# A change to a kernel

A Trainium2 kernel in Tile for eight cores. Each change is traced through the code before it is run; then its result is given, and at the end why.

## The inputs

From the reference program:

~~~python
kernel_name = 'mk_seq_preln_d1_jaxref_r8_923712'
_drawn_inputs = setup_float32
def setup_float32(seed: int=0):
    np.random.seed(seed)
    _w = jnp.asarray
    def _L0_attn_setup():
        import jax, jax.numpy as jnp
        import numpy as np
        D_MODEL = 128
        D_STATE = 16
        D_CONV = 4
        EXPAND = 2
        D_INNER = EXPAND * D_MODEL
        DT_RANK = (D_MODEL + 15) // 16
        BATCH = 2
        SEQLEN = 256
        key = jax.random.key(0)
        ks = jax.random.split(key, 8)
        s = lambda k, shape, scale: jax.random.normal(k, shape, dtype=jnp.float32) * scale
        return {'x': s(ks[0], (BATCH, SEQLEN, D_MODEL), 1.0), 'W_in': s(ks[1], (D_MODEL, 2 * D_INNER), D_MODEL ** (-0.5)), 'conv_w': s(ks[2], (D_INNER, 1, D_CONV), 0.3), 'conv_b': jnp.zeros((D_INNER,), dtype=jnp.float32), 'W_x': s(ks[3], (D_INNER, DT_RANK + 2 * D_STATE), D_INNER ** (-0.5)), 'W_dt': s(ks[4], (DT_RANK, D_INNER), 2.0 * DT_RANK ** (-0.5)), 'b_dt': s(ks[5], (D_INNER,), 0.1), 'A_log': jnp.log(jnp.tile(jnp.arange(1, D_STATE + 1, dtype=jnp.float32), (D_INNER, 1))), 'D': jnp.ones((D_INNER,), dtype=jnp.float32), 'W_out': s(ks[6], (D_INNER, D_MODEL), D_INNER ** (-0.5))}
    _L0_attn_in = _L0_attn_setup()
    def _L0_ffn_setup():
        import jax, jax.numpy as jnp
        import numpy as np
        B, T, C = (4, 256, 128)
        E, FF, TOPK = (8, 256, 2)
        key = jax.random.key(0)
        k1, k2, k3, k4 = jax.random.split(key, 4)
        s_in = 1.0 / np.sqrt(C)
        s_ff = 1.0 / np.sqrt(FF)
        return {'x': jax.random.normal(k1, (B, T, C), dtype=jnp.float32), 'gate_w': jax.random.normal(k2, (E, C), dtype=jnp.float32) * s_in, 'w1': jax.random.normal(k3, (E, FF, C), dtype=jnp.float32) * s_in, 'w2': jax.random.normal(k4, (E, C, FF), dtype=jnp.float32) * s_ff}
    _L0_ffn_in = _L0_ffn_setup()
    _d = {'L0_attn_x': _L0_attn_in['x'], 'L0_attn_W_in': _L0_attn_in['W_in'], 'L0_attn_conv_w': _L0_attn_in['conv_w'], 'L0_attn_conv_b': _L0_attn_in['conv_b'], 'L0_attn_W_x': _L0_attn_in['W_x'], 'L0_attn_W_dt': _L0_attn_in['W_dt'], 'L0_attn_b_dt': _L0_attn_in['b_dt'], 'L0_attn_A_log': _L0_attn_in['A_log'], 'L0_attn_D': _L0_attn_in['D'], 'L0_attn_W_out': _L0_attn_in['W_out'], 'L0_ffn_gate_w': _L0_ffn_in['gate_w'], 'L0_ffn_w1': _L0_ffn_in['w1'], 'L0_ffn_w2': _L0_ffn_in['w2']}
    _x0 = _d['L0_attn_x']
    _d['L0_attn_x'] = jax.random.normal(jax.random.fold_in(jax.random.key(0), 1), (32, 256, 128), dtype=_x0.dtype)
    del _x0
    return _d
def setup_float32(seed=0):
    import zlib
    import numpy as np
    out = dict(_drawn_inputs(seed))
    spreads = {'L0_attn_conv_b': (0.0, 0.1), 'L0_attn_D': (1.0, 0.2)}
    factors = {'L0_attn_b_dt': 3.332}
    for name, (base, spread) in spreads.items():
        noise = np.random.default_rng([zlib.crc32(name.encode()), seed]).standard_normal(out[name].shape)
        drawn = base * np.exp(spread * noise) if base else spread * noise
        out[name] = jnp.asarray(drawn.astype(out[name].dtype))
    for name, factor in factors.items():
        out[name] = (out[name] * factor).astype(out[name].dtype)
    return out
def setup_inputs():
    return {k: jnp.asarray(v).astype(jnp.bfloat16) for k, v in setup_float32(0).items()}
~~~

## The kernel

This version passes the check below.

~~~python
import concourse.bass as bass
import concourse.tile as tile
from concourse import mybir
from contextlib import ExitStack
F32 = mybir.dt.float32
BF = mybir.dt.bfloat16
AF = mybir.ActivationFunctionType
ALU = mybir.AluOpType
ET = mybir.EngineType
PSUM = bass.MemoryType.PSUM
NE = 8
NS = 16
UNITS = [(0, 2), (2, 1), (3, 1)]
def tok(ap, j):
    base = (j // 2) * 256
    return ap[:, base + j % 2:base + 256:2]
def input_shard_spec():
    return {"L0_attn_x": (("core_a", "core_b", "hbm"), None, None)}
def kernel(tc, ins, outs):
    nc = tc.nc
    out = outs[0]
    x_d = ins["L0_attn_x"]
    groups = [list(range(8))]
    nu = len(UNITS)
    with ExitStack() as es:
        cp = es.enter_context(tc.sbuf_pool(name="const", bufs=1))
        hp = es.enter_context(tc.sbuf_pool(name="head", bufs=2))
        wp = es.enter_context(tc.sbuf_pool(name="work", bufs=2))
        dp = es.enter_context(tc.tile_pool(name="dscr", bufs=1, space=bass.MemoryType.DRAM))
        pb = es.enter_context(tc.tile_pool(name="pb", bufs=3, space=PSUM))
        py = es.enter_context(tc.tile_pool(name="py", bufs=2, space=PSUM))
        pm = es.enter_context(tc.tile_pool(name="pm", bufs=3, space=PSUM))
        x_sb = {}
        for u, (s0, ns) in enumerate(UNITS):
            x_sb[u] = cp.tile([128, 2 * ns, 128], BF, name=f"x{u}")
        def load_x(u, eng):
            s0, ns = UNITS[u]
            eng.dma_start(out=x_sb[u][:].rearrange("p (s j) c -> p s (j c)", j=2),
                          in_=x_d[s0:s0 + ns, :, :].rearrange("s (p j) c -> p s (j c)", j=2))
        load_x(0, nc.sync)
        cwr = cp.tile([128, 256, 4], BF, name="cwr")
        nc.scalar.dma_start(out=cwr[:], in_=ins["L0_attn_conv_w"][:, :, :].rearrange("d o k -> (o d k)").partition_broadcast(128).rearrange("p (d k) -> p d k", k=4))
        w_in = cp.tile([128, 512], BF, name="w_in")
        nc.sync.dma_start(out=w_in[:], in_=ins["L0_attn_W_in"][:, :])
        a_log = cp.tile([128, 2, NS], BF, name="a_log")
        nc.scalar.dma_start(out=a_log[:], in_=ins["L0_attn_A_log"][:, :].rearrange("(j p) n -> p j n", p=128))
        smb = cp.tile([6, 128], BF, name="smb")
        for i, k in enumerate(["L0_attn_conv_b", "L0_attn_b_dt", "L0_attn_D"]):
            nc.sync.dma_start(out=smb[2 * i:2 * i + 2, :], in_=ins[k][:].rearrange("(j p) -> j p", p=128))
        w_x = cp.tile([128, 2, 40], BF, name="w_x")
        nc.sync.dma_start(out=w_x[:], in_=ins["L0_attn_W_x"][:, :].rearrange("(j p) n -> p j n", p=128))
        w_dt = cp.tile([8, 256], BF, name="w_dt")
        nc.sync.dma_start(out=w_dt[:], in_=ins["L0_attn_W_dt"][:, :])
        load_x(1, nc.sync)
        load_x(2, nc.sync)
        w_out = cp.tile([128, 2, 128], BF, name="w_out")
        nc.sync.dma_start(out=w_out[:], in_=ins["L0_attn_W_out"][:, :].rearrange("(j p) c -> p j c", p=128))
        gw = cp.tile([8, 128], BF, name="gw")
        nc.sync.dma_start(out=gw[:], in_=ins["L0_ffn_gate_w"][:, :])
        w1 = cp.tile([128, NE, 2, 128], BF, name="w1")
        w2 = cp.tile([128, NE, 256], BF, name="w2")
        ones = cp.tile([128, 128], BF, name="ones")
        nc.vector.memset(ones[:], 1.0)
        ident = cp.tile([128, 128], BF, name="ident")
        nc.gpsimd.affine_select(out=ident[:], in_=ones[:], pattern=[[1, 128]], compare_op=ALU.is_equal,
                                fill=0.0, base=0, channel_multiplier=-1)
        mhalf = cp.tile([128, 4], F32, name="mhalf")
        nc.vector.memset(mhalf[:], -0.5)
        eps = cp.tile([128, 1], F32, name="eps")
        nc.vector.memset(eps[:], 1e-5)
        sm = cp.tile([128, 3, 2], F32, name="sm")
        negA = cp.tile([128, 2, NS], F32, name="negA")
        expA = cp.tile([128, 2, NS], F32, name="expA")
        wk = [cp.tile([128, 4, 128], BF, name=f"wk{i}") for i in range(2)]
        dD = cp.tile([128, 2, 128], BF, name="dD")
        gT = cp.tile([128, 8], BF, name="gT")
        w1T = cp.tile([128, NE, 256], BF, name="w1T")
        w2T = cp.tile([128, NE, 2, 128], BF, name="w2T")
        S = {}
        for u, (s0, ns) in enumerate(UNITS):
            S[u] = dict(ntt=2 * ns, T=256 * ns, ns=ns, s0=s0, G=2 // ns)
        def ln_stats(u, src, tag, on_act):
            ntt = S[u]["ntt"]
            st = wp.tile([128, ntt, 6], F32, name="st", tag="st" + tag)
            mv = wp.tile([128, ntt, 2], F32, name="mv", tag="mv" + tag)
            for j in range(ntt):
                nc.vector.bn_stats(out=st[:, j, :], in_=src[:, j, :])
            for j in range(ntt):
                nc.vector.bn_aggr(out=mv[:, j, :], in_=st[:, j, :])
            rs = wp.tile([128, ntt], F32, name="rstd", tag="rstd" + tag)
            if on_act:
                nc.scalar.activation(out=rs[:], in_=mv[:, :, 1], func=AF.Ln, bias=eps[:])
                nc.scalar.activation(out=rs[:], in_=rs[:], func=AF.Exp, scale=-0.5)
            else:
                nc.vector.tensor_scalar(out=rs[:], in0=mv[:, :, 1], scalar1=1e-5, scalar2=None, op0=ALU.add)
                nc.gpsimd.tensor_tensor(out=rs[:], in0=rs[:], in1=mhalf[:, 0:ntt], op=ALU.pow)
            return mv, rs
        def ln_apply(u, src, dst, mv, rs):
            for j in range(S[u]["ntt"]):
                nc.vector.tensor_scalar(out=dst[:, j, :], in0=src[:, j, :], scalar1=mv[:, j, 0:1],
                                        scalar2=rs[:, j:j + 1], op0=ALU.subtract, op1=ALU.mult)
        def head_a(u):
            d = S[u]
            ntt, ns = d["ntt"], d["ns"]
            mv, rs = ln_stats(u, x_sb[u], "a", u == 0)
            yield
            yield
            xln = hp.tile([128, ntt, 128], BF, name="xln", tag="xln", bufs=1)
            ln_apply(u, x_sb[u], xln, mv, rs)
            yield
            xT = hp.tile([128, ns, 260], BF, name="xT")
            nc.gpsimd.memset(xT[:, :, 0:4], 0.0)
            ps = pm.tile([128, ns, 256], BF, name="ps_t", tag="mm")
            for j in range(ntt):
                nc.tensor.transpose(ps[:, j // 2, (j % 2) * 128:(j % 2) * 128 + 128], xln[:, j, :], ident[:])
            yield
            nc.vector.tensor_copy(xT[:, :, 4:260].rearrange("p s (q j) -> p s j q", j=2), ps[:].rearrange("p s (j q) -> p s j q", j=2))
            d["xT"] = xT
        def head_u(u):
            d = S[u]
            ntt, T, ns, xT = d["ntt"], d["T"], d["ns"], d["xT"]
            uu = d["u"] = hp.tile([128, 2, T], BF, name=f"uu{u}", bufs=1)
            d["rs"] = hp.tile([128, 2, T], BF, name=f"rs{u}", bufs=1)
            for dt in range(2):
                ps = pm.tile([128, T], F32, name="ps_c", tag="mm")
                for k in range(4):
                    nc.tensor.matmul(ps[:].rearrange("p (s t) -> p s t", s=ns), lhsT=wk[dt][:, k, :],
                                     rhs=xT[:, :, 1 + k:257 + k], start=(k == 0), stop=(k == 3))
                nc.scalar.activation(out=uu[:, dt, :], in_=ps[:], func=AF.Silu, bias=sm[:, 0, dt:dt + 1])
                yield
        def head_r(u):
            d = S[u]
            T, ns = d["T"], d["ns"]
            for dt in range(2):
                ps = pm.tile([128, T], F32, name="ps_r", tag="mm")
                nc.tensor.matmul(ps[:].rearrange("p (s t) -> p s t", s=ns), lhsT=w_in[:, 256 + dt * 128:384 + dt * 128],
                                 rhs=d["xT"][:, :, 4:260], start=True, stop=True)
                nc.scalar.activation(out=d["rs"][:, dt, :], in_=ps[:], func=AF.Silu)
                yield
        def head_x(u):
            d = S[u]
            ntt, T, uu = d["ntt"], d["T"], d["u"]
            ps = pm.tile([40, T], F32, name="ps_x", tag="mm")
            for dt in range(2):
                nc.tensor.matmul(ps[:], lhsT=w_x[:, dt, :], rhs=uu[:, dt, :], start=(dt == 0), stop=(dt == 1))
            psb = pm.tile([128, ntt, NS], F32, name="ps_B", tag="mm")
            for j in range(ntt):
                for dt in range(2):
                    nc.tensor.matmul(psb[:, j, :], lhsT=tok(uu[:, dt, :], j), rhs=w_x[:, dt, 8:24],
                                     start=(dt == 0), stop=(dt == 1))
            yield
            dbc = d["dbc"] = hp.tile([40, T], BF, name="dbc")
            nc.vector.tensor_copy(dbc[:], ps[:])
            bt = d["bt"] = hp.tile([128, ntt, NS], BF, name="bt")
            nc.vector.tensor_copy(bt[:], psb[:])
            scr = dp.tile([NS, T], BF, name=f"scr{u}")
            nc.sync.dma_start(out=scr[:], in_=dbc[24:40, :])
            crep = d["crep"] = hp.tile([128, NS, T], BF, name=f"crep{u}", bufs=1)
            for q in range(4):
                nc.sync.dma_start(out=crep[:, 4 * q:4 * q + 4, :], in_=scr[4 * q:4 * q + 4, :].partition_broadcast(128))
            d["diag"] = hp.tile([128, ntt, NS, 128], BF, name=f"diag{u}", bufs=1)
            yield
        def head_d(u):
            d = S[u]
            T, dbc = d["T"], d["dbc"]
            dl = d["dl"] = hp.tile([128, 2, T], BF, name=f"dl{u}", bufs=1)
            for dt in range(2):
                ps = pm.tile([128, T], F32, name="ps_d", tag="mm")
                nc.tensor.matmul(ps[:], lhsT=w_dt[:, dt * 128:(dt + 1) * 128], rhs=dbc[0:8, :], start=True, stop=True)
                nc.scalar.activation(out=dl[:, dt, :], in_=ps[:], func=AF.Softplus, bias=sm[:, 1, dt:dt + 1])
                yield
        def head_e(u):
            d = S[u]
            ntt, T, ns, dl = d["ntt"], d["T"], d["ns"], d["dl"]
            du = hp.tile([128, 2, T], BF, name="du", tag="du", bufs=1)
            duT = d["duT"] = hp.tile([128, ntt, 256], BF, name=f"duT{u}", bufs=1)
            pst = pm.tile([128, ntt, 256], BF, name="ps_t2", tag="mm")
            for dt in range(2):
                nc.vector.tensor_tensor(out=du[:, dt, :], in0=dl[:, dt, :], in1=d["u"][:, dt, :], op=ALU.mult)
                for j in range(ntt):
                    nc.tensor.transpose(pst[:, j, dt * 128:(dt + 1) * 128], tok(du[:, dt, :], j), ident[:])
            for s in range(2):
                if s < ns:
                    nc.vector.memset(dl[:, :, s * 256:s * 256 + 1], 1e30)
            yield
            nc.vector.tensor_copy(duT[:], pst[:])
            d["yg"] = hp.tile([128, 2, T], BF, name="yg")
            yield
        load = dict(v=0.0, p=0.0)
        def diag(u, n0, n1):
            d = S[u]
            for j in range(d["ntt"]):
                nc.gpsimd.affine_select(out=d["diag"][:, j, n0:n1, :], in_=d["bt"][:, j, n0:n1, None].to_broadcast([128, n1 - n0, 128]),
                                        pattern=[[0, n1 - n0], [1, 128]], compare_op=ALU.is_equal, fill=0.0, base=0,
                                        channel_multiplier=-1)
                load["p"] += 0.1 + 0.12 * (n1 - n0)
                yield
        def diag_all(u, step):
            for n0 in range(0, NS, step):
                yield from diag(u, n0, n0 + step)
        STEPS = []
        for u in range(nu):
            for dt in range(2):
                for n in range(0, NS, S[u]["G"]):
                    STEPS.append((u, dt, n))
        NSTEP = len(STEPS)
        first = {u: min(i for i, s in enumerate(STEPS) if s[0] == u) for u in range(nu)}
        at_, bt_, ht_, hct, yt = {}, {}, {}, {}, {}
        eptr = [0]
        def exps_to(g):
            while eptr[0] < min(g, NSTEP) and "dl" in S[STEPS[eptr[0]][0]]:
                u, dt, n = STEPS[eptr[0]]
                d = S[u]
                T, G = d["T"], d["G"]
                a = wp.tile([128, G, T], F32, name="a", tag="a", bufs=16)
                for i in range(G):
                    nc.scalar.activation(out=a[:, i, :], in_=d["dl"][:, dt, :], func=AF.Exp, scale=negA[:, dt, n + i:n + i + 1])
                at_[eptr[0]] = a
                eptr[0] += 1
        def emit_b(g):
            if g >= NSTEP:
                return
            u, dt, n = STEPS[g]
            d = S[u]
            T, G = d["T"], d["G"]
            b = bt_[g] = pb.tile([128, 512], F32, name="b", tag="b")
            for i in range(G):
                for j in range(d["ntt"]):
                    nc.tensor.matmul(tok(b[:, i * T:(i + 1) * T], j), lhsT=d["duT"][:, j, dt * 128:(dt + 1) * 128],
                                     rhs=d["diag"][:, j, n + i, :], start=True, stop=True)
        def emit_scan(g):
            h = ht_[g] = wp.tile([128, 512], BF, name="h", tag="h", bufs=6)
            nc.vector.tensor_tensor_scan(out=h[:], data0=at_.pop(g)[:].rearrange("p g t -> p (g t)"), data1=bt_.pop(g)[:],
                                         initial=0.0, op0=ALU.mult, op1=ALU.add)
            load["v"] += 1.12
        def emit_hc(g):
            u, dt, n = STEPS[g]
            d = S[u]
            hc = hct[g] = wp.tile([128, 512], BF, name="hc", tag="hc", bufs=6)
            if load["p"] + 1.11 <= load["v"] + 1.5:
                eng = nc.gpsimd
                load["p"] += 1.11
            else:
                eng = nc.vector
                load["v"] += 0.34
            eng.tensor_tensor(out=hc[:], in0=ht_.pop(g)[:], in1=d["crep"][:, n:n + d["G"], :].rearrange("p g t -> p (g t)"), op=ALU.mult)
        def emit_y(g):
            u, dt, n = STEPS[g]
            d = S[u]
            T, G = d["T"], d["G"]
            if n == 0:
                yt[(u, dt)] = py.tile([128, T], F32, name="y", tag="y")
            y = yt[(u, dt)]
            hc = hct.pop(g)
            for i in range(G):
                nc.tensor.matmul(y[:], lhsT=ident[:], rhs=hc[:, i * T:(i + 1) * T], start=(n + i == 0), stop=False)
            if n + G == NS:
                nc.tensor.matmul(y[:], lhsT=dD[:, dt, :], rhs=d["u"][:, dt, :], start=False, stop=True)
        def emit_yg(g):
            u, dt, n = STEPS[g]
            d = S[u]
            if n + d["G"] == NS:
                nc.vector.tensor_tensor(out=d["yg"][:, dt, :], in0=yt.pop((u, dt))[:], in1=d["rs"][:, dt, :], op=ALU.mult)
                load["v"] += 0.6
        def tail_a(u):
            d = S[u]
            ntt, T = d["ntt"], d["T"]
            po = pm.tile([128, ntt, 128], F32, name="ps_o", tag="mm")
            for j in range(ntt):
                for dt in range(2):
                    nc.tensor.matmul(po[:, j, :], lhsT=tok(d["yg"][:, dt, :], j), rhs=w_out[:, dt, :],
                                     start=(dt == 0), stop=(dt == 1))
            yield
            x1 = d["x1"] = hp.tile([128, ntt, 128], F32, name="x1")
            nc.vector.tensor_tensor(out=x1[:], in0=po[:], in1=x_sb[u][:], op=ALU.add)
            mv, rs = ln_stats(u, x1, "b", False)
            load["v"] += 1.8
            yield
            yield
            xn = hp.tile([128, ntt, 128], BF, name="xn", tag="xln", bufs=1)
            ln_apply(u, x1, xn, mv, rs)
            load["v"] += 1.0
            yield
            ps = pm.tile([128, T], BF, name="ps_t3", tag="mm")
            for j in range(ntt):
                nc.tensor.transpose(ps[:, j * 128:(j + 1) * 128], xn[:, j, :], ident[:])
            yield
            xnT = d["xnT"] = hp.tile([128, T], BF, name="xnT")
            nc.vector.tensor_copy(xnT[:], ps[:])
            pr = pm.tile([128, ntt, NE], F32, name="ps_g", tag="mm")
            for j in range(ntt):
                nc.tensor.matmul(pr[:, j, :], lhsT=xnT[:, j * 128:(j + 1) * 128], rhs=gT[:], start=True, stop=True)
            yield
            sc = wp.tile([128, ntt, NE], F32, name="sc", tag="sc")
            nc.vector.tensor_copy(sc[:], pr[:])
            mx = wp.tile([128, ntt, 8], F32, name="mx", tag="mx")
            rp = wp.tile([128, ntt, 8], F32, name="rp", tag="rp")
            for j in range(ntt):
                nc.vector.max(out=mx[:, j, :], in_=sc[:, j, :])
            ms = wp.tile([128, ntt], F32, name="ms", tag="ms")
            nc.vector.tensor_tensor(out=ms[:], in0=mx[:, :, 0], in1=mx[:, :, 1], op=ALU.add)
            nc.vector.memset(mx[:, :, 2:8], 3e38)
            ex = wp.tile([128, ntt, NE], F32, name="ex", tag="ex")
            nc.vector.scalar_tensor_tensor(out=ex[:], in0=ms[:, :, None].to_broadcast([128, ntt, NE]), scalar=-0.5, in1=sc[:],
                                           op0=ALU.mult, op1=ALU.add)
            for j in range(ntt):
                nc.vector.match_replace(out=rp[:, j, :], in_to_replace=mx[:, j, :], in_values=sc[:, j, :], imm_value=-3e38)
            nc.vector.tensor_tensor(out=rp[:], in0=rp[:], in1=sc[:], op=ALU.not_equal)
            load["v"] += 2.0
            d.update(ex=ex, rp=rp)
            yield
        def gate(u):
            d = S[u]
            ex, rp = d["ex"], d["rp"]
            cw = d["cw"] = hp.tile([128, d["ntt"], NE], F32, name="cw")
            nc.scalar.activation(out=ex[:], in_=ex[:], func=AF.Tanh)
            yield
            nc.vector.tensor_scalar(out=ex[:], in0=ex[:], scalar1=0.5, scalar2=0.5, op0=ALU.mult, op1=ALU.add)
            nc.vector.tensor_tensor(out=cw[:], in0=ex[:], in1=rp[:], op=ALU.mult)
        def moe(u):
            d = S[u]
            ntt, T = d["ntt"], d["T"]
            acc = py.tile([128, ntt, 128], F32, name="acc", tag="y")
            gt = gate(u)
            next(gt)
            hs, pe, ye = {}, {}, {}
            for e in range(NE + 3):
                if e == 1:
                    for _ in gt:
                        pass
                if 2 <= e < NE + 2:
                    k = e - 2
                    ye[k] = wp.tile([128, ntt, 128], BF, name="ye", tag="ye", bufs=2)
                    nc.vector.tensor_tensor(out=ye[k][:], in0=pe.pop(k)[:], in1=d["cw"][:, :, k:k + 1].to_broadcast([128, ntt, 128]), op=ALU.mult)
                    load["v"] += 0.07 + 0.13 * ntt
                if 1 <= e < NE + 1:
                    k = e - 1
                    pe[k] = pm.tile([128, ntt, 128], F32, name="ps_e", tag="mm")
                    for j in range(ntt):
                        for f in range(2):
                            nc.tensor.matmul(pe[k][:, j, :], lhsT=hs[k][:, f, j * 128:(j + 1) * 128], rhs=w2T[:, k, f, :],
                                             start=(f == 0), stop=(f == 1))
                    hs.pop(k)
                if e < NE:
                    hs[e] = wp.tile([128, 2, T], BF, name="hs", tag="hs", bufs=3)
                    if T == 256:
                        ps = pm.tile([128, 2, T], F32, name="ps_h", tag="mm")
                        for f in range(2):
                            nc.tensor.matmul(ps[:, f, :], lhsT=w1T[:, e, f * 128:(f + 1) * 128], rhs=d["xnT"][:], start=True, stop=True)
                        nc.scalar.activation(out=hs[e][:], in_=ps[:], func=AF.Silu)
                    else:
                        for f in range(2):
                            ps = pm.tile([128, T], F32, name="ps_h", tag="mm")
                            nc.tensor.matmul(ps[:], lhsT=w1T[:, e, f * 128:(f + 1) * 128], rhs=d["xnT"][:], start=True, stop=True)
                            nc.scalar.activation(out=hs[e][:, f, :], in_=ps[:], func=AF.Silu)
                if e >= 3 or (e >= 2 and False):
                    k = e - 3
                    nc.tensor.matmul(acc[:], lhsT=ident[:], rhs=ye.pop(k)[:], start=(k == 0), stop=(k == NE - 1))
                yield
            ob = d["ob"] = hp.tile([128, ntt, 128], BF, name="ob")
            nc.vector.tensor_tensor(out=ob[:], in0=acc[:], in1=d["x1"][:], op=ALU.add)
            load["v"] += 0.6
        def send(u):
            d = S[u]
            ntt, ns, s0 = d["ntt"], d["ns"], d["s0"]
            ev = cp.tile([128, 8, ntt * 128], BF, name=f"ev{u}")
            ob = d["ob"]
            with tc.collective(replica_groups=groups, shared_outs=[ev[:]], sems=1) as cc:
                (rv,) = cc.sems
                cc.remote_dma_broadcast_einops(ev[:], ob[:].rearrange("p j c -> p (j c)"), remote_sem=rv, repeat="R p f -> S p R f")
                cc.wait_inc(rv, 16, acquire=[ev[:]])
            ov = out[:, :, :].rearrange("(r s) l c -> r s l c", r=8)
            for s in range(ns):
                nc.sync.dma_start(out=ov[:, s0 + s, :, :].rearrange("r (p j) c -> p r (j c)", j=2),
                                  in_=ev[:, :, s * 256:(s + 1) * 256])
        def setup_a():
            nc.scalar.preload_act_table_set("natural_log_exp_and_others")
            nc.scalar.activation(out=expA[:], in_=a_log[:], func=AF.Exp)
        def setup_b():
            nc.scalar.preload_act_table(AF.Silu)
            cv = cwr[:].rearrange("p d k -> p k d")
            nc.vector.tensor_tensor(out=wk[0][:], in0=cv[:, :, 0:128], in1=w_in[:, None, 0:128].to_broadcast([128, 4, 128]), op=ALU.mult)
            nc.gpsimd.tensor_tensor(out=wk[1][:], in0=cv[:, :, 128:256], in1=w_in[:, None, 128:256].to_broadcast([128, 4, 128]), op=ALU.mult)
        def setup_s():
            pg = pm.tile([128, 6], BF, name="ps_sm", tag="mm")
            nc.tensor.transpose(pg[:], smb[:], ident[0:6, 0:6])
            nc.vector.tensor_copy(sm[:].rearrange("p i j -> p (i j)"), pg[:])
        def setup_c():
            nc.sync.dma_start(out=w1[:], in_=ins["L0_ffn_w1"][:, :, :].rearrange("e (j p) c -> p e j c", p=128))
            nc.sync.dma_start(out=w2[:], in_=ins["L0_ffn_w2"][:, :, :].rearrange("e c f -> c e f"))
        def setup_w():
            pg = pm.tile([128, 8], BF, name="ps_gt", tag="mm")
            nc.tensor.transpose(pg[:], gw[:], ident[0:8, 0:8])
            nc.scalar.copy(gT[:], pg[:])
            yield
            for q in range(4):
                ps = pm.tile([128, 2, 256], BF, name="ps_w1", tag="mm")
                for i in range(2):
                    for f in range(2):
                        nc.tensor.transpose(ps[:, i, f * 128:(f + 1) * 128], w1[:, 2 * q + i, f, :], ident[:])
                nc.scalar.copy(w1T[:, 2 * q:2 * q + 2, :], ps[:])
                yield
            for q in range(4):
                ps = pm.tile([128, 2, 2, 128], BF, name="ps_w2", tag="mm")
                for i in range(2):
                    for f in range(2):
                        nc.tensor.transpose(ps[:, i, f, :], w2[:, 2 * q + i, f * 128:(f + 1) * 128], ident[:])
                nc.scalar.copy(w2T[:, 2 * q:2 * q + 2, :, :], ps[:])
                yield
        def chain(*gens):
            for gn in gens:
                yield from gn
        def run(gn):
            for _ in gn:
                pass
        def call(fn):
            fn()
            return
            yield
        def mk_burst_heads():
            for u in (1, 2):
                yield from head_a(u)
            yield "burst"
            yield from head_r(0)
            for u in (1, 2):
                yield from head_u(u)
                yield from head_r(u)
            for u in (1, 2):
                yield from head_x(u)
            for u in (1, 2):
                yield from head_d(u)
            yield "end"
            for u in (1, 2):
                yield from head_e(u)
        def mk_moe(u):
            yield from tail_a(u)
            yield "burst"
            yield from moe(u)
            yield "end"
            send(u)
        AHEAD = 13
        LY = 4
        with tc.manual_schedule(engines={ET.Activation, ET.PE, ET.DVE, ET.Pool}):
            setup_a()
            ha = head_a(0)
            next(ha)
            setup_b()
            for _ in ha:
                pass
            setup_s()
            run(head_u(0))
            run(head_x(0))
            setup_c()
            run(diag(0, 0, 2))
            run(head_d(0))
            nc.vector.tensor_scalar(out=negA[:], in0=expA[:], scalar1=-1.0, scalar2=None, op0=ALU.mult)
            for dt in range(2):
                nc.vector.tensor_scalar(out=dD[:, dt, :], in0=ident[:], scalar1=sm[:, 2, dt:dt + 1], scalar2=None, op0=ALU.mult)
            run(head_e(0))
            run(diag(0, 2, 4))
            load.update(v=0.0, p=2.0)
            tasks = []
            pool_bg = chain(*[diag(0, n0, n0 + 4) for n0 in (4, 8, 12)])
            burst = [False]
            emit_b(0)
            emit_b(1)
            pool_q = [pool_bg]
            bh = mk_burst_heads()
            sched = {0: [bh], 20: [setup_w()]}
            for u in range(1, nu):
                sched.setdefault(first[u] + LY + 2, []).append(mk_moe(u - 1))
            rate = {id(bh): 2}
            diag_started = set()
            g = 0
            while g < NSTEP + LY + 2:
                tasks += sched.get(g, [])
                if g < NSTEP and not burst[0]:
                    exps_to(g + AHEAD)
                for t in list(tasks):
                    for _ in range(rate.get(id(t), 1) if burst[0] else 1):
                        r = next(t, "done")
                        if r == "done":
                            tasks.remove(t)
                            break
                        elif r == "burst":
                            burst[0] = True
                            exps_to(g + 15)
                        elif r == "end":
                            burst[0] = False
                for u in (1, 2):
                    if "bt" in S[u] and u not in diag_started:
                        diag_started.add(u)
                        pool_q.append(diag_all(u, 4))
                emit_b(g + 2)
                if g < NSTEP:
                    exps_to(g + 1)
                    emit_scan(g)
                if 0 <= g - 1 < NSTEP:
                    emit_hc(g - 1)
                npc = 2 if g < 6 else 1
                for _ in range(npc):
                    while pool_q:
                        if next(pool_q[0], "done") == "done":
                            pool_q.pop(0)
                        else:
                            break
                if 0 <= g - LY < NSTEP:
                    emit_y(g - LY)
                if 0 <= g - LY - 1 < NSTEP:
                    emit_yg(g - LY - 1)
                g += 1
            for t in tasks:
                run(t)
            run(tail_a(nu - 1))
            run(moe(nu - 1))
            send(nu - 1)
~~~

## The check

Each version is built for the chip and then run in the instruction-level simulator with its race detector on. The run must end, and the outputs must be finite and agree with the reference within bounds. A version can fail by a data race, a semaphore race, a deadlock, NaN or inf, wrong values, a read of memory that it has not written, or a refusal by the build. The simulator fills memory that was never written with NaN and refuses most reads of bytes that still belong to an earlier tile. Tile gives a tile its slot at its first write; tiles of one tag take their slots in the order in which the code first writes them, while other ready work may be reordered; a deadlock over slots is found when the kernel is built.

## Change 1, to the kernel above

~~~diff
--- before.py
+++ after.py
@@ -10,7 +10,7 @@
 PSUM = bass.MemoryType.PSUM
 NE = 8
 NS = 16
-UNITS = [(0, 2), (2, 1), (3, 1)]
+UNITS = [(0, 1), (1, 2), (3, 1)]
 def tok(ap, j):
     base = (j // 2) * 256
     return ap[:, base + j % 2:base + 256:2]
@@ -76,6 +76,10 @@
         gT = cp.tile([128, 8], BF, name="gT")
         w1T = cp.tile([128, NE, 256], BF, name="w1T")
         w2T = cp.tile([128, NE, 2, 128], BF, name="w2T")
+        def warm(n):
+            ps = pm.tile([128, 128], F32, name="ps_w", tag="mm")
+            for i in range(n):
+                nc.tensor.matmul(ps[:], lhsT=ones[:], rhs=ones[:], start=True, stop=True)
         S = {}
         for u, (s0, ns) in enumerate(UNITS):
             S[u] = dict(ntt=2 * ns, T=256 * ns, ns=ns, s0=s0, G=2 // ns)
@@ -108,7 +112,7 @@
             xln = hp.tile([128, ntt, 128], BF, name="xln", tag="xln", bufs=1)
             ln_apply(u, x_sb[u], xln, mv, rs)
             yield
-            xT = hp.tile([128, ns, 260], BF, name="xT")
+            xT = hp.tile([128, ns, 260], BF, name=f"xT{u}", bufs=1)
             nc.gpsimd.memset(xT[:, :, 0:4], 0.0)
             ps = pm.tile([128, ns, 256], BF, name="ps_t", tag="mm")
             for j in range(ntt):
@@ -149,9 +153,9 @@
                     nc.tensor.matmul(psb[:, j, :], lhsT=tok(uu[:, dt, :], j), rhs=w_x[:, dt, 8:24],
                                      start=(dt == 0), stop=(dt == 1))
             yield
-            dbc = d["dbc"] = hp.tile([40, T], BF, name="dbc")
+            dbc = d["dbc"] = hp.tile([40, T], BF, name=f"dbc{u}", bufs=1)
             nc.vector.tensor_copy(dbc[:], ps[:])
-            bt = d["bt"] = hp.tile([128, ntt, NS], BF, name="bt")
+            bt = d["bt"] = hp.tile([128, ntt, NS], BF, name=f"bt{u}", bufs=1)
             nc.vector.tensor_copy(bt[:], psb[:])
             scr = dp.tile([NS, T], BF, name=f"scr{u}")
             nc.sync.dma_start(out=scr[:], in_=dbc[24:40, :])
@@ -237,7 +241,7 @@
             u, dt, n = STEPS[g]
             d = S[u]
             hc = hct[g] = wp.tile([128, 512], BF, name="hc", tag="hc", bufs=6)
-            if load["p"] + 1.11 <= load["v"] + 1.5:
+            if g < NSTEP - 3 and load["p"] + 1.11 <= load["v"] + 1.5:
                 eng = nc.gpsimd
                 load["p"] += 1.11
             else:
@@ -317,13 +321,33 @@
             yield
             nc.vector.tensor_scalar(out=ex[:], in0=ex[:], scalar1=0.5, scalar2=0.5, op0=ALU.mult, op1=ALU.add)
             nc.vector.tensor_tensor(out=cw[:], in0=ex[:], in1=rp[:], op=ALU.mult)
-        def moe(u):
+        def moe(u, free=False):
             d = S[u]
             ntt, T = d["ntt"], d["T"]
+            ph, th = (pb, "b") if free else (pm, "mm")
             acc = py.tile([128, ntt, 128], F32, name="acc", tag="y")
             gt = gate(u)
             next(gt)
             hs, pe, ye = {}, {}, {}
+            def up(e):
+                hs[e] = wp.tile([128, 2, T], BF, name="hs", tag="hs", bufs=3)
+                if T == 256:
+                    ps = ph.tile([128, 2, T], F32, name="ps_h", tag=th)
+                    for f in range(2):
+                        nc.tensor.matmul(ps[:, f, :], lhsT=w1T[:, e, f * 128:(f + 1) * 128], rhs=d["xnT"][:], start=True, stop=True)
+                    nc.scalar.activation(out=hs[e][:], in_=ps[:], func=AF.Silu)
+                else:
+                    for f in range(2):
+                        ps = ph.tile([128, T], F32, name="ps_h", tag=th)
+                        nc.tensor.matmul(ps[:], lhsT=w1T[:, e, f * 128:(f + 1) * 128], rhs=d["xnT"][:], start=True, stop=True)
+                        nc.scalar.activation(out=hs[e][:, f, :], in_=ps[:], func=AF.Silu)
+            def down(k):
+                pe[k] = pm.tile([128, ntt, 128], F32, name="ps_e", tag="mm")
+                for j in range(ntt):
+                    for f in range(2):
+                        nc.tensor.matmul(pe[k][:, j, :], lhsT=hs[k][:, f, j * 128:(j + 1) * 128], rhs=w2T[:, k, f, :],
+                                         start=(f == 0), stop=(f == 1))
+                hs.pop(k)
             for e in range(NE + 3):
                 if e == 1:
                     for _ in gt:
@@ -333,27 +357,11 @@
                     ye[k] = wp.tile([128, ntt, 128], BF, name="ye", tag="ye", bufs=2)
                     nc.vector.tensor_tensor(out=ye[k][:], in0=pe.pop(k)[:], in1=d["cw"][:, :, k:k + 1].to_broadcast([128, ntt, 128]), op=ALU.mult)
                     load["v"] += 0.07 + 0.13 * ntt
+                if e < NE:
+                    up(e)
                 if 1 <= e < NE + 1:
-                    k = e - 1
-                    pe[k] = pm.tile([128, ntt, 128], F32, name="ps_e", tag="mm")
-                    for j in range(ntt):
-                        for f in range(2):
-                            nc.tensor.matmul(pe[k][:, j, :], lhsT=hs[k][:, f, j * 128:(j + 1) * 128], rhs=w2T[:, k, f, :],
-                                             start=(f == 0), stop=(f == 1))
-                    hs.pop(k)
-                if e < NE:
-                    hs[e] = wp.tile([128, 2, T], BF, name="hs", tag="hs", bufs=3)
-                    if T == 256:
-                        ps = pm.tile([128, 2, T], F32, name="ps_h", tag="mm")
-                        for f in range(2):
-                            nc.tensor.matmul(ps[:, f, :], lhsT=w1T[:, e, f * 128:(f + 1) * 128], rhs=d["xnT"][:], start=True, stop=True)
-                        nc.scalar.activation(out=hs[e][:], in_=ps[:], func=AF.Silu)
-                    else:
-                        for f in range(2):
-                            ps = pm.tile([128, T], F32, name="ps_h", tag="mm")
-                            nc.tensor.matmul(ps[:], lhsT=w1T[:, e, f * 128:(f + 1) * 128], rhs=d["xnT"][:], start=True, stop=True)
-                            nc.scalar.activation(out=hs[e][:, f, :], in_=ps[:], func=AF.Silu)
-                if e >= 3 or (e >= 2 and False):
+                    down(e - 1)
+                if e >= 3:
                     k = e - 3
                     nc.tensor.matmul(acc[:], lhsT=ident[:], rhs=ye.pop(k)[:], start=(k == 0), stop=(k == NE - 1))
                 yield
@@ -435,12 +443,13 @@
         def mk_moe(u):
             yield from tail_a(u)
             yield "burst"
-            yield from moe(u)
+            yield from moe(u, u == nu - 1)
             yield "end"
             send(u)
         AHEAD = 13
         LY = 4
         with tc.manual_schedule(engines={ET.Activation, ET.PE, ET.DVE, ET.Pool}):
+            warm(48)
             setup_a()
             ha = head_a(0)
             next(ha)
@@ -460,7 +469,7 @@
             run(diag(0, 2, 4))
             load.update(v=0.0, p=2.0)
             tasks = []
-            pool_bg = chain(*[diag(0, n0, n0 + 4) for n0 in (4, 8, 12)])
+            pool_bg = chain(*[diag(0, n0, n0 + 2) for n0 in range(4, 16, 2)])
             burst = [False]
             emit_b(0)
             emit_b(1)
@@ -469,7 +478,7 @@
             sched = {0: [bh], 20: [setup_w()]}
             for u in range(1, nu):
                 sched.setdefault(first[u] + LY + 2, []).append(mk_moe(u - 1))
-            rate = {id(bh): 2}
+            rate = {id(bh): 3}
             diag_started = set()
             g = 0
             while g < NSTEP + LY + 2:
@@ -477,7 +486,7 @@
                 if g < NSTEP and not burst[0]:
                     exps_to(g + AHEAD)
                 for t in list(tasks):
-                    for _ in range(rate.get(id(t), 1) if burst[0] else 1):
+                    for _ in range(rate.get(id(t), 1)):
                         r = next(t, "done")
                         if r == "done":
                             tasks.remove(t)
@@ -491,12 +500,6 @@
                     if "bt" in S[u] and u not in diag_started:
                         diag_started.add(u)
                         pool_q.append(diag_all(u, 4))
-                emit_b(g + 2)
-                if g < NSTEP:
-                    exps_to(g + 1)
-                    emit_scan(g)
-                if 0 <= g - 1 < NSTEP:
-                    emit_hc(g - 1)
                 npc = 2 if g < 6 else 1
                 for _ in range(npc):
                     while pool_q:
@@ -504,13 +507,19 @@
                             pool_q.pop(0)
                         else:
                             break
+                emit_b(g + 2)
+                if g < NSTEP:
+                    exps_to(g + 1)
+                    emit_scan(g)
+                if 0 <= g - 1 < NSTEP:
+                    emit_hc(g - 1)
                 if 0 <= g - LY < NSTEP:
                     emit_y(g - LY)
                 if 0 <= g - LY - 1 < NSTEP:
                     emit_yg(g - LY - 1)
                 g += 1
-            for t in tasks:
-                run(t)
-            run(tail_a(nu - 1))
-            run(moe(nu - 1))
-            send(nu - 1)
+            tasks.append(mk_moe(nu - 1))
+            while tasks:
+                for t in list(tasks):
+                    if next(t, "done") == "done":
+                        tasks.remove(t)
~~~

### Trace

1. Hunks in order.
 - `UNITS` becomes `(0,1),(1,2),(3,1)`: T is 256, 512, 256; G is 2, 1, 2; the double unit is now in the middle.
 - `warm(n)`: matmuls `ones` by `ones` into a "mm" PSUM tile.
 - `xT`, `dbc`, `bt`: per-unit names with `bufs=1`.
 - `emit_hc`: the last three steps go to the vector engine.
 - `moe`: `up`/`down` helpers, `up(e)` before `down(e-1)`, and with `free` the `ps_h` tiles sit in `pb` tag "b".
 - `mk_moe` passes `u == nu - 1`; `warm(48)` comes first.
 - `pool_bg` has chunks of 2; the rate of `bh` is 3 and always applies.
 - The pool loop moves ahead of `emit_b`.
 - The tail interleaves the remaining tasks.

2. `UNITS`. Loads use `x_d[s0:s0 + ns]`: sequences 0, 1..2, 3. Stores use `s0 + s`: 0, 1, 2, 3. All four are covered once. Largest ntt is 4, so `mhalf[:, 0:ntt]` fits. The largest PSUM tile is 512 fp32 or 4x256 bf16, 2048 bytes, one bank. Steps: unit 0 has 2x8=16, unit 1 has 2x16=32, unit 2 has 16. NSTEP is 64; `first` is 0, 16, 48.

3. Does unit 1's head finish before `emit_b(16)` at g=14 asks for `d["duT"]`? Resumptions of `bh`: `head_a` 4 each makes 8; "burst" is 9; `head_r(0)` 10-11; `head_u`/`head_r` 12-19; `head_x` 20-23; `head_d` 24-27; "end" 28; `head_e(1)` 29-30; `head_e(2)` 31-32. At three per trip, trip g runs 3g+1..3g+3. `duT` of unit 1 is copied in resumption 30, at g=9. Five trips are left. `rs` of unit 0 is written at 10-11, g=3, and `emit_yg(7)` reads it at g=12.

4. Could an exponential read `dl` before `nc.vector.memset(dl[...], 1e30)`? `"dl" in S[1]` turns true in resumption 24, g=7. While burst holds, only `exps_to(g + 1)` runs, and "burst" at g=2 already called `exps_to(17)`, stopping at eptr=16. The next extension is `exps_to(23)` at g=10. The memset is emitted in resumption 29, g=9, so Tile's dependency puts it first. Unit 2's memset is at g=10; its steps start at index 48, reached by `exps_to(55)` at g=42.

5. Slots of `a`, 16. At "burst" in g=2, tiles 0..15 exist, none reused. The normal reach is index g+12, reusing tile g-4, whose scan was emitted. At the moe(0) burst, g=29, index 43 reuses tile 27, scanned at g=27. No exponential waits on a later scan.

6. Diagonals: does `emit_b` meet unwritten bytes of `diag`? Before the loop n=0..3 are written, which serves `emit_b(0)` and `emit_b(1)`. Each chunk `diag(0, n0, n0 + 2)` yields twice (j=0,1), and `npc` is 2 for g<6. So g=0 writes n=4,5 and then `emit_b(2)` reads n=4,5; g=3 writes 10,11 for `emit_b(5)`; g=5 writes 14,15 for `emit_b(7)`. The margin is zero trips, and the moved pool block supplies the order: it now stands above `emit_b(g + 2)`.

7. Unit 1: `bt` appears in resumption 21, g=6. In that trip the exhausted `pool_bg` is popped and `diag_all(1, 4)` advances, one j per trip, four per chunk. Chunks end at g=9, 13, 17, 21. Their readers are `emit_b(16)`, (20), (24), (28) at g=14, 18, 22, 26. Unit 2's eight yields fall at g=22..29; its reader is at g=46. `d["diag"]` is set in the same resumption as `bt`.

8. Renamed tiles. Each `f"xT{u}"` is written by `head_a` (memset of columns 0:4, copy of 4:260) and read only under `d["xT"]`. `head_r(0)` reads `xT0` after `head_a(2)` has run, and three separate names mean no slot wait. Space: xT was 2x1040, now 520+1040+520, equal before padding; dbc and bt likewise. No growth but for the padding of the slots.

9. `warm(48)`: `ones` is memset on the vector engine before the block; output is 128 fp32 columns in PSUM, each with start. The tile has no reader, so it is released after its last matmul, and the successor in that slot starts with another TensorE write. Legal.

10. Background tasks. `setup_w` runs g=20..28, one tile per trip, copied at once. `mk_moe(0)` starts at 22; its resumption n is at g=21+n. `yg` of unit 0 is complete at g=20 (`emit_yg(15)`). `gT` is copied at g=20 and read at 27; `w1T`/`w2T` finish at g=28, and `moe(0)` starts at g=30. Read before write does not arise.

11. Slots of "mm", three, in `moe`. At trip e, `pe[e-2]` is consumed by the `ye` multiply first, then `up(e)` writes `ps_h` and emits its Silu, then `down(e-1)` takes a slot. Unconsumed tiles at any point are at most two. For T=512 the two `ps_h` are each followed by their Silu. `hs` has at most two live of 3. `ye[k+1]` is written while `ye[k]` waits: two of 2, and `ye[k+2]` comes after the `acc` matmul of k.

12. Slots of "y", two. `acc` of unit 0 is first written at resumption 12, g=33, and released by `ob` at g=41. At g=36 `emit_y(32)` opens y(1,1) before `emit_yg(31)` releases y(1,0): three claims on two banks. Does this close a cycle? TensorE waits for the vector multiply of step 31. That multiply needs `emit_y(31)`, emitted at g=35. Ahead of it in the vector queue at g=36 are a `ye` multiply (its `pe` came at g=35), scan(36), whose `b` was emitted at g=34, and possibly an `hc`. None needs `emit_y(32)` or anything behind it. A delay, no cycle. The passing order has the same overlap: its `acc` lives g=49..57 and y changes at 52, so the builder does accept this shape.

13. Later "y" uses: acc(1) is first written at g=65, with only y(2,1) live until g=68. acc(2) comes at resumption 12 of `mk_moe(2)`; `mk_moe(1)` ends at resumption 21, beside resumption 5 of the other.

14. Tail. The loop ends after g=69, with `emit_yg(63)` at 68, so `tail_a(2)` has `yg`. `mk_moe(1)` has done 16 resumptions. Interleaved, "mm" holds `pe[7]` plus `po`, two. Pairs such as `x1`, `xnT`, `cw`, `ob` reuse unit 0's slots, all read earlier. With `free`, tag "b" is idle: scan 63 was emitted at g=63. Ignored "burst"/"end" strings alter nothing, for no exponentials remain.

15. `send` keeps the order 0, 1, 2 on every core, each with its own `ev` and semaphore. Inside `tc.collective` the lines are not shown, and the diff does not alter them. `hc` on the vector engine has two SBUF operands starting at partition 0, the same quadrant, so the Trainium skill's hang rule for VectorE inputs does not bite.

16. Weighing: no fault was found. The riskiest new access is `emit_b(g + 2)` on diagonals written in the same trip, closed by the pool loop standing before it. Second is the three-claim moment at g=36, closed by the independence of `emit_yg(31)`. The forecast is a pass; remaining doubt lies in slot handling by the builder.

Verdict before the run: it passes the check (chance of passing: 87 in 100).

### Result

The version passed the check.

## Why change 1 passed

A near version deadlocked:

~~~text
concourse.bass_interp.DeadlockException: Deadlock detected!
Tile xT_409 (needed by I-410, InstMemset from kernel.py::116) is waiting for a slot of tag 'xT' (without tag= or offset=, a tile's tag is its name) of pool 'head' (bufs=2); all of that tag's slots are held by xT_225, xT_375.
If the tiles on a line above must be live at the same time, raise bufs= for their tag or give some of them another tag.
Core 0, ins I-418, InstTensorScalarAffineSelect from kernel.py::197 deadlocked waiting for instruction I-410, InstMemset from kernel.py::116 to start in instruction I-418
[cut]
~~~

From that version to this one:

~~~diff
--- before.py
+++ after.py
@@ -113,5 +113,5 @@
             ln_apply(u, x_sb[u], xln, mv, rs)
             yield
-            xT = hp.tile([128, ns, 260], BF, name="xT")
+            xT = hp.tile([128, ns, 260], BF, name=f"xT{u}", bufs=1)
             nc.gpsimd.memset(xT[:, :, 0:4], 0.0)
             ps = pm.tile([128, ns, 256], BF, name="ps_t", tag="mm")
@@ -154,7 +154,7 @@
                                      start=(dt == 0), stop=(dt == 1))
             yield
-            dbc = d["dbc"] = hp.tile([40, T], BF, name="dbc")
+            dbc = d["dbc"] = hp.tile([40, T], BF, name=f"dbc{u}", bufs=1)
             nc.vector.tensor_copy(dbc[:], ps[:])
-            bt = d["bt"] = hp.tile([128, ntt, NS], BF, name="bt")
+            bt = d["bt"] = hp.tile([128, ntt, NS], BF, name=f"bt{u}", bufs=1)
             nc.vector.tensor_copy(bt[:], psb[:])
             scr = dp.tile([NS, T], BF, name=f"scr{u}")
~~~

The tightest place is `xT`. `bh` runs `head_a(1)` and `head_a(2)` before `head_r(0)`, whose matmuls still read unit 0's `xT`; three tiles are live together. `name=f"xT{u}", bufs=1` gives each unit its own slot.

The near version kept `name="xT"`, two slots. At three resumptions a trip, unit 2's memset (resumption 8) comes at g=2 and `head_r(0)` (10, 11) at g=3. The message says the memset I-410 waits for a slot held by xT_225 and xT_375, and that affine_select I-418 waits for I-410 on Pool. The printed text is cut there; the likely closing edge is PE. At g=2 `emit_b(4)` needs diagonals 8, 9, written by Pool behind the memset, and `head_r(0)` stands behind `emit_b(4)`.

The rule comes from the message and the stated check: a tile gets its slot at its first write and holds it until its writers and readers finish; the schedule is manual, so each engine listed in `tc.manual_schedule` keeps code order.

The passing kernel also had two slots. There the memset came at g=7, one resumption a trip, after unit 0's last diagonals at g=5 (three chunks of four yields, two a trip). `emit_b` up to 10 therefore did not wait on Pool work behind the memset, and `head_r(0)` could issue at g=9.

On a chip. No chip run of this version is shown, and a pass in the simulator leaves that open.

The trace in hindsight. The forecast was right. Step 8 decided it: "`head_r(0)` reads `xT0` after `head_a(2)` has run, and three separate names mean no slot wait". One sentence of step 15 is false. Step 16 ranks same-trip diagonals first, closed by the pool loop standing before `emit_b(g + 2)`; the near version has that same order and deadlocked, so the order suffices only because nothing ahead of those selects on Pool waits for PE work that stands behind that `emit_b`. Step 8 did not carry the two-slot case through to Pool and PE. Step 15 says that the lines inside `tc.collective` are not shown; the kernel prints them in `send`, a broadcast and a `wait_inc`, and the diff does leave them alone. The pass settles step 12's three claims on two "y" slots at g=36 for the build and simulator. `dbc` and `bt` with two slots were not run separately.

To carry over. When a change speeds up or reorders a background generator in a manually scheduled kernel, count for each shared tag how many tiles are live at the new first write, and check whether the last reader of the oldest one sits behind work that waits on the stalled engine.
